# A change to a kernel

A Trainium2 kernel in raw Bass. Each change is traced through the code before it is run; then its result is given, and at the end why.

## The inputs

From the reference program:

~~~python
kernel_name = 'mk_decoder_postln_d1_seqx_r8_07e46f'
~~~

The reference program's inputs, by name, type and shape:

~~~text
x: float32 [4, 256, 256]
ctx_1024: float32 [4, 256, 128]
L0_attn_w_qkv: float32 [6144, 256]
L0_attn_w_o: float32 [256, 2048]
L0_xattn_Wq: float32 [128, 128]
L0_xattn_bq: float32 [128]
L0_xattn_Wk: float32 [128, 128]
L0_xattn_bk: float32 [128]
L0_ffn_weight: float32 [256, 256]
L0_ffn_gate_w: float32 [8, 256]
L0_ffn_A_w: float32 [8, 16, 256]
L0_ffn_B_w: float32 [8, 256, 16]
~~~

## The kernel

This version passes the check below. Parts that the changes do not touch are left out, as marked.

~~~python
from contextlib import ExitStack
import concourse.bass as bass
from concourse import mybir
F32 = mybir.dt.float32
F32R = mybir.dt.float32r
ALU = mybir.AluOpType
ACT = mybir.ActivationFunctionType
AX = mybir.AxisListType
P = 128
BATCH, SEQ, DM = 4, 256, 256
HEADS, HD, WINDOW = 16, 128, 64
CTX = 128
EXPERTS, RANK = 8, 16
LORA_ALPHA = 16.0
EPS = 1e-5
SCALE = float(HD) ** -0.5
TOK = BATCH * SEQ
KT = DM // P
TILES = TOK // P
GROUPS = HEADS // 2
HALF = HEADS
UNITS = 2 * HALF
PAIR = 2 * SEQ
S0 = SEQ // 2
SW = 2 * S0
TW = SW + WINDOW
LOGITS = EXPERTS + EXPERTS * RANK
FW = DM + LOGITS
PIECE = 512
WV, WO = 2, 3
def build(nc, x_nat, x_T, ctx_T, w_qk, w_v, w_o, cross_wT, ffn_T, lora_bT,
          rope_cos, rope_sin, score_mask, identity, below, out):
    ctx = ExitStack()
    with ctx:
        def sb(name, shape, dt=F32):
            return ctx.enter_context(nc.sbuf_tensor(name, shape, dt))
        def bank(name):
            return ctx.enter_context(nc.psum_tensor(name, [P, 512], F32))
        def sem(name):
            return ctx.enter_context(nc.semaphore(name))
        x_hi = sb("x_hi", [P, KT, TOK], F32R)
        x_lo = sb("x_lo", [P, KT, TOK], F32R)
        acc = sb("acc", [P, TILES, DM])
        stage = sb("stage", [P, 4, PIECE])
        gates_sb = sb("gates_sb", [P, TILES, LOGITS])
        lora = sb("lora", [P, 2, 2, 2 * P])
        qk_hi = sb("qk_hi", [P, 2, 2, KT, HD], F32R)
        qk_lo = sb("qk_lo", [P, 2, 2, KT, HD], F32R)
        v_hi = sb("v_hi", [P, KT, HEADS * HD], F32R)
        v_lo = sb("v_lo", [P, KT, HEADS * HD], F32R)
        o_hi = sb("o_hi", [P, HEADS * DM], F32R)
        o_lo = sb("o_lo", [P, HEADS * DM], F32R)
        rope = sb("rope", [P, 4, PAIR])
        qr = sb("qr", [P, 2, PAIR])
        kr = sb("kr", [P, 2, PAIR])
        masked = sb("masked", [P, 2, SW])
        probs = sb("probs", [P, 2, 2, SW])
        probs_T = sb("probs_T", [P, 2, TW])
        vals = sb("vals", [P, 2 * PAIR * 2])
        head_hi = sb("head_hi", [P, 4, PAIR], F32R)
        head_lo = sb("head_lo", [P, 4, PAIR], F32R)
        energy = sb("energy", [P, BATCH, 2, SEQ])
        mix_T = sb("mix_T", [P, BATCH, 2, SEQ])
        xqk = sb("xqk", [P, 2 * TOK])
        xq_sb, xk_sb = xqk[:, 0:TOK], xqk[:, TOK:2 * TOK]
        cosT = sb("cosT", [P, SEQ])
        sinT = sb("sinT", [P, SEQ])
# ... lines 68 to 90 left out
        carried = sb("carried", [P, 2, TILES])
        rstd = sb("rstd", [P, 3, TILES])
        average = sb("average", [P, P])
        power = sb("power", [P, 2])
        nlmax = sb("nlmax", [P, TILES])
        ebias = sb("ebias", [P, TILES])
        lexp = sb("lexp", [P, TILES, EXPERTS])
        before = sb("before", [P, TILES, EXPERTS, 2, EXPERTS])
        rank = sb("rank", [P, TILES * EXPERTS])
        chosen = sb("chosen", [P, TILES, EXPERTS])
        gsum = sb("gsum", [P, TILES])
        ginv = sb("ginv", [P, TILES])
        x_first = rope[:, 0:2, :]
        x_second = acc[:, TOK // DM:, :].rearrange("p (a b) n -> p a (b n)", a=KT)
        ctx_sb = acc[:, 0:TOK // DM, :].rearrange("p a n -> p (a n)")
        B0, B1 = (0, 2), (2, 2)
        T4, T5, T6, T7 = ((i, 1) for i in range(4, TILES))
        T45, T67 = (4, 2), (6, 2)
        def end(part):
            return part[0] + part[1]
        def four_vals(n):
            return (vals, xqk)[1 - n // 4 % 2][:, :].rearrange("p (t n) -> p t n", t=4)
        def pair_vals(u):
            place = vals[:, :] if u < 4 else mix_T[:, :, :, :].rearrange("p b k n -> p (b k n)")
            return place.rearrange("p (a b m n) -> p a b m n", a=2, b=2, m=2)[:, u // 2 % 2, u % 2, :, :]
        def values_of(p):
            return [2 * p, 2 * p + 1] if p < 2 else [p + 2] if p < UNITS - 2 else []
        def x1_T(part):
            i, n = part
            return energy[:, i // 2 % 2, :, i % 2 * P:(i % 2 + n) * P]
        def x2_T(part):
            i, n = part
            return energy[:, 2 + i // 2 % 2, :, i % 2 * P:(i % 2 + n) * P]
        def lora_t(part):
            i, n = part
            return lora[:, 0, i // 2 % 2, i % 2 * P:(i % 2 + n) * P].rearrange("p (m n) -> p m n", n=P)
        def lora_tT(part):
            i, n = part
            return lora[:, 1, i // 2 % 2, i % 2 * P:(i % 2 + n) * P]
        def rows(part):
            return acc[:, part[0]:end(part), :]
        bank_q, bank_k, bank_v, bank_o = (bank(n) for n in ("bank_q", "bank_k", "bank_v", "bank_o"))
        bank_s = [bank("bank_s0"), bank("bank_s1")]
        bank_y = [bank("bank_y0"), bank("bank_y1")]
        proj_bank = [bank_y[0], bank_y[1], bank_o, bank_v]
        bank_t = {UNITS - 3: bank_q, UNITS - 2: bank_k, UNITS - 1: bank_q}
        bank_vals = {1: bank_y[0], 3: bank_y[1]}
        bank_mix = {0: bank_v, 2: bank_v}
        bank_a = {0: bank_v, 2: bank_v, 4: bank_q, 5: bank_s[0], 6: bank_o, 7: bank_s[1]}
        bank_b = {0: bank_v, 2: bank_v, 4: bank_y[0], 5: bank_v, 6: bank_y[1], 7: bank_k}
        ctx_in, xT2_in, tab_in, mask_in, nat_in, ffn_in = (
            sem(n) for n in ("ctx_in", "xT2_in", "tab_in", "mask_in", "nat_in", "ffn_in"))
        xT_in = [sem(f"xT_in{k}") for k in range(KT)]
        piece_in = [sem(f"piece_in{i}") for i in range(4)]
        hi_done = [sem(f"hi_done{i}") for i in range(4)]
        lo_done = [sem(f"lo_done{i}") for i in range(4)]
        xhi_done, xlo_done, x2hi_done, x2lo_done = (
            sem(n) for n in ("xhi_done", "xlo_done", "x2hi_done", "x2lo_done"))
        zeroed, warmed = sem("zeroed"), sem("warmed")
        xproj_ready, xproj_copied = sem("xproj_ready"), sem("xproj_copied")
        energy_ready, energy_copied, xmax_done, xexp_done, xinv_done, energy_done = (
            sem(n) for n in ("energy_ready", "energy_copied", "xmax_done", "xexp_done", "xinv_done", "energy_done"))
        mix_ready, mix_copied = sem("mix_ready"), sem("mix_copied")
        q_ready, k_ready, v_ready, v_copied = (sem(n) for n in ("q_ready", "k_ready", "v_ready", "v_copied"))
        q_scaled, k_scaled, q_rotated, k_rotated = (
            sem(n) for n in ("q_scaled", "k_scaled", "q_rotated", "k_rotated"))
        scores_ready, masked_done, exp_done, rinv_done, probs_done = (
            sem(n) for n in ("scores_ready", "masked_done", "exp_done", "rinv_done", "probs_done"))
        t_ready, t_copied, o_ready = sem("t_ready"), sem("t_copied"), sem("o_ready")
        head_hi_done, head_done = sem("head_hi_done"), sem("head_done")
        y_ready, x1_summed = sem("y_ready"), sem("x1_summed")
        ln_moments = [sem(f"ln_moments{i}") for i in range(3)]
        ln_stats, ln_carried, ln_spread = sem("ln_stats"), sem("ln_carried"), sem("ln_spread")
        ln_rstd = [sem(f"ln_rstd{i}") for i in range(3)]
        weight_sums, weight_mean, weight_centred = sem("weight_sums"), sem("weight_mean"), sem("weight_centred")
        x1T_ready, x1T_copied = sem("x1T_ready"), sem("x1T_copied")
        xm_ready, x2_summed, x2T_ready, x2T_copied = (
            sem(n) for n in ("xm_ready", "x2_summed", "x2T_ready", "x2T_copied"))
        mix_mean, mix_centred = sem("mix_mean"), sem("mix_centred")
        own_added, ff_ready, ff_copied, lmax_done, lexp_done, gate_step, lora_done = (
            sem(n) for n in ("own_added", "ff_ready", "ff_copied", "lmax_done", "lexp_done", "gate_step",
                             "lora_done"))
        lT_ready, lT_copied, f_ready, x3_summed, x3_done, x3_done_act = (
            sem(n) for n in ("lT_ready", "lT_copied", "f_ready", "x3_summed", "x3_done", "x3_done_act"))
        out_done = sem("out_done")
        def wait(eng, semaphore, value):
            if value > 0:
                eng.wait_ge(semaphore, value)
        def half(u):
            return u // HALF
        def group(u):
            return u // 2 % GROUPS
        V_AT = {-1: 1, 0: 2, 1: 3, 3: 4, 4: 5, 6: 6, 7: 7}
        def loads_vo(u):
            return half(u) == 0
        def staged(piece):
            if piece == WV:
                return stage[:, piece, :].rearrange("p (k n) -> p k n", k=KT)
            return stage[:, piece, :]
        def qk_part(which, u):
            return which[:, u % 2, :, :, :].rearrange("p a k n -> p (a k n)")
        def v_part(which, g):
            return which[:, :, g * 2 * HD:(g + 1) * 2 * HD]
        def o_part(which, g):
            return which[:, g * 2 * DM:(g + 1) * 2 * DM]
        block = ctx.enter_context(nc.Block())
        @block.sync
        def _(sp):
            def load_qk(u):
                wait(sp, lo_done[u % 2], u // 2)
                j = u % 2
                sp.dma_start(stage[:, j, :], w_qk[group(u), :, j * PIECE:(j + 1) * PIECE]).then_inc(piece_in[j], 16)
            def load_v(g):
                wait(sp, lo_done[WV], g)
                sp.dma_start(stage[:, WV, :], w_v[g, :, :]).then_inc(piece_in[WV], 16)
            def load_o(g):
                wait(sp, lo_done[WO], g)
                sp.dma_start(stage[:, WO, :], w_o[g, :, :]).then_inc(piece_in[WO], 16)
            sp.dma_start(x_first[:, 0, :], x_T[:, 0, 0:PAIR]).then_inc(xT_in[0], 16)
            sp.dma_start(x_first[:, 1, :], x_T[:, 1, 0:PAIR]).then_inc(xT_in[1], 16)
            sp.dma_start(cosT[:, :], rope_cos).then_inc(tab_in, 16)
            sp.dma_start(sinT[:, :], rope_sin).then_inc(tab_in, 16)
            sp.dma_start(cross_w[:, :], cross_wT).then_inc(ctx_in, 16)
            sp.dma_start(ctx_sb, ctx_T).then_inc(ctx_in, 16)
            load_qk(1)
            sp.dma_start(mask[:, :], score_mask).then_inc(mask_in, 16)
            sp.dma_start(ident_pad[:, :], identity).then_inc(mask_in, 16)
            load_v(0)
            load_qk(2)
            load_qk(3)
            load_o(0)
            load_v(1)
            load_qk(4)
            sp.dma_start(x_second, x_T[:, :, PAIR:2 * PAIR]).then_inc(xT2_in, 16)
            load_v(2)
            for p in range(1, UNITS - 4):
                load_qk(p + 4)
                if p in V_AT:
                    load_v(V_AT[p])
                if p % 2 == 0 and p // 2 < GROUPS:
                    load_o(p // 2)
                if p == 6:
                    sp.dma_start(ffn_w[:, :, :], ffn_T).then_inc(ffn_in, 16)
                    sp.dma_start(lora_b[:, :], lora_bT).then_inc(ffn_in, 16)
                    sp.dma_start(tri[:, :], below).then_inc(ffn_in, 16)
                if p == 8:
                    sp.wait_ge(xproj_ready, 4)
                    sp.wait_ge(x2lo_done, 1)
                    sp.dma_start(acc[:, :, :], x_nat).then_inc(nat_in, 16)
            for part, done, count in ((B0, x3_done_act, 2), (B1, x3_done_act, 4), (T4, x3_done_act, 5),
                                      (T5, x3_done_act, 6), (T7, x3_done, 1)):
                sp.wait_ge(done, count)
                sp.dma_start(out[:, part[0]:end(part), :], rows(part)).then_inc(out_done, 16)
            sp.wait_ge(out_done, 16 * 6)
        @block.tensor
        def _(pe):
            def three_passes(dst, w, x, first, last, **more):
                for n, (a, b) in enumerate(((0, 0), (0, 1), (1, 0))):
                    mm = pe.matmul(dst, w[a], x[b], start=first and n == 0, stop=last and n == 2, **more)
                return mm
            def tokens(u):
                return slice(half(u) * PAIR, (half(u) + 1) * PAIR)
            def project(dst, what, u):
                for k in range(KT):
                    mm = three_passes(dst[:, :], (qk_hi[:, u % 2, what, k, :], qk_lo[:, u % 2, what, k, :]),
                                      (x_hi[:, k, tokens(u)], x_lo[:, k, tokens(u)]), k == 0, k == KT - 1)
                return mm
            def keep_busy():
                pe.wait_ge(zeroed, 1)
                for _ in range(10):
                    pe.matmul(bank_v[:, 0:P], average[:, :], average[:, :], start=True, stop=True)
            def first_projections():
                pe.wait_ge(hi_done[0], 1)
                for k in range(KT):
                    for x, done in ((x_hi, xhi_done), (x_lo, xlo_done)):
                        pe.wait_ge(done, k + 1)
                        for what, dst in enumerate((bank_q, bank_k)):
                            pe.matmul(dst[:, :], qk_hi[:, 0, what, k, :], x[:, k, tokens(0)],
                                      start=(k == 0 and x is x_hi), stop=False)
                pe.wait_ge(lo_done[0], 1)
                for what, (dst, ready) in enumerate(((bank_q, q_ready), (bank_k, k_ready))):
                    for k in range(KT):
                        mm = pe.matmul(dst[:, :], qk_lo[:, 0, what, k, :], x_hi[:, k, tokens(0)],
                                       start=False, stop=(k == KT - 1))
                    mm.then_inc(ready, 1)
            def q_project(u):
                pe.wait_ge(lo_done[u % 2], u // 2 + 1)
                if u == HALF:
                    pe.wait_ge(x2lo_done, 1)
                wait(pe, q_scaled, u)
                project(bank_q, 0, u).then_inc(q_ready, 1)
            def k_project(u):
                wait(pe, k_scaled, u)
                project(bank_k, 1, u).then_inc(k_ready, 1)
            def pair_values(u):
                g, b = group(u), u % 2
                for m in range(2):
                    tok = b * SEQ + m * P
                    for k in range(KT):
                        mm = three_passes(bank_vals.get(u, bank_v)[:, m * 2 * HD:(m + 1) * 2 * HD],
                                          (x_hi[:, k, tok:tok + P], x_lo[:, k, tok:tok + P]),
                                          [v_part(v, g)[:, k, :] for v in (v_hi, v_lo)], k == 0, k == KT - 1)
                return mm
            def four_values(n):
                four, tok = n // 4 * 4, n % 4 * P + half(n) * PAIR
                heads = slice(four % HALF * HD, (four % HALF + 4) * HD)
                for k in range(KT):
                    mm = three_passes(bank_v[:, :], (x_hi[:, k, tok:tok + P], x_lo[:, k, tok:tok + P]),
                                      (v_hi[:, k, heads], v_lo[:, k, heads]), k == 0, k == KT - 1)
                return mm
            def v_project(n):
                if n < 8:
                    pe.wait_ge(lo_done[WV], group(n) + 1)
                elif n < HALF:
                    pe.wait_ge(lo_done[WV], 2 * (n // 4) + 2)
                elif n == HALF:
                    pe.wait_ge(x2lo_done, 1)
                if n in bank_vals:
                    pe.wait_ge(xproj_copied, 2)
                else:
                    wait(pe, v_copied, n)
                (pair_values if n < 8 else four_values)(n).then_inc(v_ready, 1)
            def scores(u):
                pe.wait_ge(q_rotated, u + 1)
                pe.wait_ge(k_rotated, u + 1)
                wait(pe, masked_done, 2 * u)
                q, k = qr[:, u % 2, :], kr[:, u % 2, :]
                for b in range(2):
                    o = b * SEQ
                    pe.matmul(bank_s[b][:, 0:S0], q[:, o:o + P], k[:, o:o + P], start=True, stop=True,
                              skip_group_check=True)
                    mm = pe.matmul(bank_s[b][:, S0:SW + WINDOW], q[:, o + P:o + SEQ], k[:, o + WINDOW:o + SEQ],
                                   start=True, stop=True, skip_group_check=True)
                    mm.then_inc(scores_ready, 1)
            def transposes(u):
                pe.wait_ge(probs_done, u + 1)
                dst = bank_t.get(u, bank_o)
                if u not in bank_t:
                    wait(pe, head_done, u)
                elif dst is bank_q:
                    pe.wait_ge(q_scaled, UNITS)
                else:
                    pe.wait_ge(k_scaled, UNITS)
                for b in range(2):
                    p, o = probs[:, u % 2, b, :], b * SEQ
                    pe.transpose(dst[:, o:o + P], p[:, S0:SW], ident)
                    mm = pe.transpose(dst[:, o + P:o + SEQ], p[:, 0:S0], ident)
                mm.then_inc(t_ready, 1)
            def attend(u):
                if u in bank_t:
                    pe.wait_ge(head_done, u)
                pe.wait_ge(v_copied, 2 * (u // 2) + 2 if u < 8 else 4 * (u // 4) + 4)
                pe.wait_ge(t_copied, u + 1)
                for b in range(2):
                    o = b * SEQ
                    if u < 8:
                        v = pair_vals(u - u % 2 + b)[:, :, u % 2 * HD:(u % 2 + 1) * HD]
                    else:
                        v = four_vals(u)[:, 2 * b:2 * b + 2, u % 4 * HD:(u % 4 + 1) * HD]
                    pe.matmul(bank_o[:, o:o + P + WINDOW], v[:, 0, :], probs_T[:, b, P:TW],
                              start=True, stop=False, skip_group_check=True)
                    mm = pe.matmul(bank_o[:, o + P:o + SEQ], v[:, 1, :], probs_T[:, b, 0:P],
                                   start=False, stop=True, skip_group_check=True)
                mm.then_inc(o_ready, 1)
            def out_project(u):
                g, b = group(u), u % 2
                if loads_vo(u):
                    pe.wait_ge(lo_done[WO], g + 1)
                if u == b and b < 2:
                    pe.wait_ge(v_copied, 4)
                if u == HALF + b:
# ... lines 362 to 365 left out
            def out_project_half(u, m):
                g, b, pair = group(u), u % 2, u // 2 % 2
                pe.wait_ge(head_done, 2 * (u // 2) + 2)
                c = b * SEQ + m * P
                for j in range(2):
                    slot = 2 * pair + j
                    rhs = [o_part(w, g)[:, j * DM:(j + 1) * DM] for w in (o_hi, o_lo)]
                    mm = three_passes(bank_y[b][:, m * DM:(m + 1) * DM],
                                      (head_hi[:, slot, c:c + P], head_lo[:, slot, c:c + P]), rhs,
                                      g == 0 and m == 0 and j == 0, g == GROUPS - 1 and m == 1 and j == 1,
                                      skip_group_check=True)
                return mm
            def cross_project(n):
                pe.wait_ge(ctx_in, 32)
                w, o = (xq_w, xk_w)[n % 2], (n // 2) * PAIR
                pe.matmul(proj_bank[n][:, :], w[:, :], ctx_sb[:, o:o + PAIR],
                          start=True, stop=True).then_inc(xproj_ready, 1)
            def cross_energy(b):
                pe.wait_ge(xproj_copied, 4)
                for m in range(2):
                    o = b * SEQ
                    mm = pe.matmul(bank_v[:, m * SEQ:(m + 1) * SEQ], xq_sb[:, o + m * P:o + (m + 1) * P],
                                   xk_sb[:, o:o + SEQ], start=True, stop=True)
                mm.then_inc(energy_ready, 1)
            def cross_transposes(b):
                pe.wait_ge(energy_done, b + 1)
                for k in range(2):
                    for m in range(2):
                        c = k * SEQ + m * P
                        mm = pe.transpose(bank_v[:, c:c + P], energy[:, b, m, k * P:(k + 1) * P], ident)
                mm.then_inc(mix_ready, 1)
            def transpose_part(part, dst):
                i, n = part
                for k in range(KT):
                    for m in range(n):
                        c = (k * n + m) * P
                        mm = pe.transpose(dst[:, c:c + P], acc[:, i + m, k * P:(k + 1) * P], ident)
                return mm
            def x1_transposes(part):
                pe.wait_ge(x1_summed, end(part))
                transpose_part(part, bank_a[part[0]]).then_inc(x1T_ready, part[1])
# ... lines 407 to 415 left out
            def x2_transposes(part):
                pe.wait_ge(x2_summed, end(part))
                transpose_part(part, bank_a[part[0]]).then_inc(x2T_ready, part[1])
# ... lines 419 to 429 left out
            def lora_transposes(part):
                i, n = part
                pe.wait_ge(lora_done, end(part))
                for m in range(n):
                    mm = pe.transpose(bank_a[i][:, m * P:(m + 1) * P], lora_t(part)[:, m, :], ident)
                mm.then_inc(lT_ready, n)
            def dense(part, m):
                i = part[0]
                if part == B0:
                    pe.wait_ge(weight_centred, KT + 1)
                for k in range(KT):
                    pe.matmul(bank_b[i][:, m * DM:(m + 1) * DM], x2_T(part)[:, k, m * P:(m + 1) * P],
                              ffn_w[:, k, 0:DM], start=(k == 0), stop=False)
            def low_rank(part, m):
                return pe.matmul(bank_b[part[0]][:, m * DM:(m + 1) * DM], lora_tT(part)[:, m * P:(m + 1) * P],
                                 lora_b[:, :], start=False, stop=True)
            def feed_forward(part):
                pe.wait_ge(lT_copied, end(part))
                for m in range(part[1]):
                    dense(part, m)
                    mm = low_rank(part, m)
                mm.then_inc(f_ready, part[1])
            def last_low_rank(part):
                pe.wait_ge(lT_copied, end(part))
                low_rank(part, 0).then_inc(f_ready, 1)
# ... lines 455 to 496 left out
                if p == 24:
                    pe.wait_ge(x2_summed, end(B1))
                if p == 25:
                    pe.wait_ge(x2T_copied, end(B1))
                if p == 26:
                    pe.wait_ge(ff_copied, end(B1))
                if p == 27:
                    pe.wait_ge(lT_copied, end(B0))
                if p == 28:
                    pe.wait_ge(x3_summed, end(B0))
            keep_busy()
            first_projections()
            for n in range(4):
                cross_project(n)
            q_project(1)
            k_project(1)
            pe.wait_ge(mask_in, 32)
            for p in range(UNITS - 2):
                scores(p)
                if p >= 1:
                    bank_v_free(p - 1)
                for n in values_of(p):
                    v_project(n)
                if p >= 4:
                    out_project(p - 4)
                if p >= 1:
                    transposes(p - 1)
                q_project(p + 2)
                k_project(p + 2)
# ... lines 526 to 579 left out
        def _(dve):
            def rotate(u, ready, rotated, src, n):
                dve.wait_ge(ready, u + 1)
                wait(dve, rotated, u)
                h = HD // 2
                def both(rows):
                    return rows.rearrange("p (b n) -> p b n", b=2)
                def table(rows):
                    return rows.unsqueeze(1).to_broadcast([rows.shape[0], 2, SEQ])
# ... lines 589 to 591 left out
            def q_scale(u):
                rotate(u, q_ready, q_rotated, bank_q, 0).then_inc(q_scaled, 1)
            def k_scale(u):
                rotate(u, k_ready, k_rotated, bank_k, 2).then_inc(k_scaled, 1)
            def mask_and_max(u):
                def block(rows, b, o, cols, scored):
                    return dve.tensor_tensor_reduce(cols(masked[rows, b, o:o + S0]), scored,
                                                    cols(mask[rows, o:o + S0]), -SCALE, 3e38, ALU.add, ALU.min,
                                                    nmin[rows, b, o // S0:o // S0 + 1])
                def whole(cols):
                    return cols
                def halves(cols):
                    return cols.rearrange("p (a n) -> p a n", a=2)
                low, high = slice(0, WINDOW), slice(WINDOW, P)
                wait(dve, exp_done, u)
                for b in range(2):
                    dve.wait_ge(scores_ready, 2 * u + b + 1)
                    dve.memset(carrier[0:1, 2 * u + b:2 * u + b + 1], 0.0)
                    block(slice(0, P), b, 0, whole, bank_s[b][:, 0:S0])
                    block(low, b, S0, halves, halves(bank_s[b][low, S0:SW])[:, ::-1, :])
                    block(high, b, S0, whole, bank_s[b][high, S0 + WINDOW:SW + WINDOW]).then_inc(masked_done, 1)
            def invert_sums(u):
                dve.wait_ge(exp_done, u + 1)
                dve.reciprocal(rinv[:, :], rsum[:, :]).then_inc(rinv_done, 1)
            def head_low(u):
                dve.wait_ge(head_hi_done, u + 1)
                dve.tensor_tensor(head_lo[:, u % 4, :], bank_o[:, :], head_hi[:, u % 4, :].bitcast(F32),
                                  ALU.subtract).then_inc(head_done, 1)
            def cross_max(b):
                dve.wait_ge(energy_copied, b + 1)
                dve.tensor_reduce(xmax[:, b, :], energy[:, b, :, :], AX.X, ALU.max, negate=True).then_inc(xmax_done, 1)
# ... lines 623 to 631 left out
            def split_x_first():
                dve.wait_ge(xT_in[0], 16)
                dve.tensor_copy(x_hi[:, 0, 0:PAIR], x_first[:, 0, :]).then_inc(xhi_done, 1)
                for k in range(KT):
                    dve.wait_ge(xhi_done, k + 1)
                    dve.tensor_tensor(x_lo[:, k, 0:PAIR], x_first[:, k, :], x_hi[:, k, 0:PAIR].bitcast(F32),
                                      ALU.subtract).then_inc(xlo_done, 1)
            counted = 0
            def moments_of(norm, part, summed):
# ... lines 641 to 649 left out
            def flat(part):
                return rows(part).rearrange("p m n -> p (m n)")
            def add_attention(part):
                i, n = part
                b, m = i // 2 % 2, i % 2
                dve.wait_ge(y_ready, UNITS // 2 * (i // 4) + HALF - 1 + b)
                if part == B0:
                    dve.wait_ge(nat_in, 16)
                dve.tensor_tensor(flat(part), bank_y[b][:, m * DM:(m + n) * DM], flat(part),
                                  ALU.add).then_inc(x1_summed, n)
            def ln1_sums(part):
                dve.wait_ge(x1_summed, end(part))
                moments_of(0, part, flat(part))
            def ln2_sums(part):
                dve.wait_ge(x2_summed, end(part))
                moments_of(1, part, flat(part))
            def ln3_sums(part):
                dve.wait_ge(x3_summed, end(part))
                moments_of(2, part, flat(part))
            def last_ln3_sums(part):
                dve.wait_ge(f_ready, end(part))
                moments_of(2, part, bank_b[part[0]][:, 0:DM])
            def norm_apply(part, summed, done):
                i = part[0]
                dve.wait_ge(ln_rstd[2], end(part))
                dve.tensor_scalar(acc[:, i, :], summed, rstd[:, 2, i:i + 1], None, ALU.mult).then_inc(done, 1)
            def sum_weights():
                dve.wait_ge(own_added, KT)
                dve.tensor_reduce(fsum[:, 0:KT], ffn_w[:, :, 0:DM], AX.X, ALU.add).then_inc(weight_sums, 1)
                dve.tensor_reduce(fsum[:, KT:KT + 1], lora_b[:, :], AX.X, ALU.add).then_inc(weight_sums, 1)
            steps = 0
            def counted_gate(instruction):
                nonlocal steps
                steps += 1
                instruction.then_inc(gate_step, 1)
                return steps
# ... lines 686 to 750 left out
                    ln3_sums(B0)
            dve.memset(warm[:, :], 0.0).then_inc(warmed, 1)
            dve.memset(average[:, :], 1.0 / DM).then_inc(zeroed, 1)
            split_x_first()
            dve.memset(power[:, :], -0.5).then_inc(zeroed, 1)
            dve.memset(probs_T[P - WINDOW:P, :, 0:WINDOW], 0.0).then_inc(zeroed, 1)
            dve.memset(probs_T[0:WINDOW, :, SW:TW], 0.0).then_inc(zeroed, 1)
            dve.wait_ge(tab_in, 32)
            dve.wait_ge(xlo_done, KT)
            q_scale(0)
            k_scale(0)
            q_scale(1)
            dve.wait_ge(mask_in, 32)
            for p in range(UNITS):
                if 2 <= p < UNITS - 2:
                    head_low(p - 2)
                mask_and_max(p)
                if p == 0:
                    k_scale(1)
                if p >= UNITS - 2:
                    head_low(p - 2)
                invert_sums(p)
                between(p)
                if p + 2 < UNITS:
                    q_scale(p + 2)
                if p + 2 < UNITS:
                    k_scale(p + 2)
            head_low(UNITS - 2)
            ln3_sums(B1)
            head_low(UNITS - 1)
            for part in (T4, T5, T6, T7):
                add_attention(part)
            for part in (T4, T5, T6, T7):
                ln1_sums(part)
            for part in (T4, T5, T6, T7):
                ln2_sums(part)
            gate_weights(T45, gate_ranks(T45))
            gate_weights(T67, gate_ranks(T67))
            for part in (T4, T5, T6, T7):
                last_ln3_sums(part)
            norm_apply(T7, bank_b[7][:, 0:DM], x3_done)
        @block.scalar
        def _(act):
            def weight_high(u):
                act.wait_ge(piece_in[u % 2], 16 * (u // 2 + 1))
                wait(act, k_ready, u - 1)
                act.activation(qk_part(qk_hi, u), staged(u % 2), ACT.Copy).then_inc(hi_done[u % 2], 1)
            def v_high(g):
                act.wait_ge(piece_in[WV], 16 * (g + 1))
                act.activation(v_part(v_hi, g), staged(WV), ACT.Copy).then_inc(hi_done[WV], 1)
            def o_high(g):
                act.wait_ge(piece_in[WO], 16 * (g + 1))
                act.activation(o_part(o_hi, g), staged(WO), ACT.Copy).then_inc(hi_done[WO], 1)
            def copy_probs(u):
                act.wait_ge(t_ready, u + 1)
                wait(act, o_ready, u)
                if u == 0:
                    act.wait_ge(zeroed, 4)
                t = bank_t.get(u, bank_o)[:, :].rearrange("p (b n) -> p b n", b=2)
                low, high = slice(0, WINDOW), slice(WINDOW, P)
                act.activation(probs_T[:, :, WINDOW:SW], t[:, :, WINDOW:SW], ACT.Copy)
                act.activation(probs_T[low, :, 0:WINDOW], t[low, :, 0:WINDOW], ACT.Copy)
                act.activation(probs_T[high, :, SW:TW], t[high, :, 0:WINDOW], ACT.Copy).then_inc(t_copied, 1)
            def head_high(u):
                act.wait_ge(o_ready, u + 1)
                wait(act, y_ready, 2 * (u // 2) - 2)
                act.activation(head_hi[:, u % 4, :], bank_o[:, :], ACT.Copy).then_inc(head_hi_done, 1)
            def exps(u):
                wait(act, t_ready, u - 1)
                for b in range(2):
                    act.wait_ge(masked_done, 2 * u + b + 1)
                    if b == 0:
                        wait(act, probs_done, u)
                    for c in range(2):
                        o = slice(c * S0, (c + 1) * S0)
                        last = act.activation(probs[:, u % 2, b, o], masked[:, b, o], ACT.Exp,
                                              bias=nmin[:, b, c:c + 1], scale=-1.0,
                                              accum_out=rsum[:, 2 * b + c:2 * b + c + 1])
                last.then_inc(exp_done, 1)
            def normalise(u):
                act.wait_ge(rinv_done, u + 1)
                for b in range(2):
                    for c in range(2):
                        part = probs[:, u % 2, b, c * S0:(c + 1) * S0]
                        last = act.activation(part, part, ACT.Copy, scale=rinv[:, 2 * b + c:2 * b + c + 1])
                last.then_inc(probs_done, 1)
            def copy_values(n):
                act.wait_ge(v_ready, n + 1)
                if n < 8:
                    dst = pair_vals(n).rearrange("p m n -> p (m n)")
                else:
                    dst = four_vals(n)[:, n % 4, :]
                    act.wait_ge(o_ready, n // 4 * 4 - 4)
                act.activation(dst, bank_vals.get(n, bank_v)[:, :], ACT.Copy).then_inc(v_copied, 1)
            def add_bias(n):
                act.wait_ge(xproj_ready, n + 1)
                dst, o = (xq_sb, xk_sb)[n % 2], (n // 2) * PAIR
                act.activation(dst[:, o:o + PAIR], proj_bank[n][:, :], ACT.Identity,
                               bias=xbias[:, n % 2:n % 2 + 1]).then_inc(xproj_copied, 1)
            def copy_energy(b):
                act.wait_ge(energy_ready, b + 1)
                act.activation(energy[:, b, :, :].rearrange("p m n -> p (m n)"), bank_v[:, :],
                               ACT.Copy).then_inc(energy_copied, 1)
            def cross_exps(b):
                act.wait_ge(xmax_done, b + 1)
                for m in range(2):
                    last = act.activation(energy[:, b, m, :], energy[:, b, m, :], ACT.Exp,
                                          bias=xmax[:, b, m:m + 1], accum_out=xsum[:, b, m:m + 1])
                last.then_inc(xexp_done, 1)
            def copy_mix(b):
# ... lines 861 to 866 left out
                last.then_inc(mix_copied, 1)
            def norm_apply(part, summed, done):
                act.wait_ge(ln_rstd[2], end(part))
                for m in range(part[0], end(part)):
                    act.activation(acc[:, m, :], summed(m), ACT.Copy, scale=rstd[:, 2, m:m + 1]).then_inc(done, 1)
            def in_rows(m):
                return acc[:, m, :]
            def in_bank(m):
                return bank_b[m][:, 0:DM]
            def copy_T(src, dst, part, copied):
                n = part[1] * P
                act.activation(dst, src[:, 0:KT * n].rearrange("p (k n) -> p k n", k=KT),
                               ACT.Copy).then_inc(copied, part[1])
            def copy_x1T(part):
                act.wait_ge(x1T_ready, end(part))
                copy_T(bank_a[part[0]], x1_T(part), part, x1T_copied)
            def copy_x2T(part):
                act.wait_ge(x2T_ready, end(part))
                copy_T(bank_a[part[0]], x2_T(part), part, x2T_copied)
            def copy_sums(part, ready, src, summed):
                act.wait_ge(ready, end(part))
                act.activation(rows(part).rearrange("p m n -> p (m n)"), src[:, 0:part[1] * DM],
                               ACT.Copy).then_inc(summed, part[1])
            def copy_mixed(part):
                act.wait_ge(ln_moments[0], end(part))
                copy_sums(part, xm_ready, bank_mix.get(part[0], bank_b[part[0]]), x2_summed)
            def copy_fed(part):
                act.wait_ge(ln_moments[1], end(part))
                copy_sums(part, f_ready, bank_b[part[0]], x3_summed)
            def copy_gates(part):
                i, n = part
                act.wait_ge(ff_ready, end(part))
                act.activation(gates_sb[:, i:end(part), :].rearrange("p m n -> p (m n)"),
                               bank_a[i][:, 0:n * LOGITS], ACT.Copy).then_inc(ff_copied, n)
            def gate_exps(part):
                act.wait_ge(lmax_done, end(part))
                for i in range(part[0], end(part)):
                    act.activation(lexp[:, i, :], gates_sb[:, i, 0:EXPERTS], ACT.Exp, bias=ebias[:, i:i + 1],
                                   scale=rstd[:, 1, i:i + 1]).then_inc(lexp_done, 1)
            def copy_loraT(part):
                act.wait_ge(lT_ready, end(part))
                act.activation(lora_tT(part), bank_a[part[0]][:, 0:part[1] * P],
                               ACT.Copy, scale=LORA_ALPHA).then_inc(lT_copied, part[1])
            def has_piece(p):
                return p < BATCH or p in (9, 11, 13, 15) or 19 <= p <= 28
# ... lines 912 to 931 left out
                    copy_gates(B1)
                if p == 27:
                    copy_loraT(B0)
                if p == 28:
                    copy_fed(B0)
            def last_in(p):
                if p in (4, 6, 8, 10):
                    cross_exps((p - 4) // 2)
                if p == 23:
                    gate_exps(B0)
                if p == 27:
                    gate_exps(B1)
            act.dma_start(stage[:, 0, :], w_qk[0, :, 0:PIECE]).then_inc(piece_in[0], 16)
            act.wait_ge(warmed, 1)
            act.activation(warm[:, 0:1], warm[:, 1:2], ACT.Exp)
            weight_high(0)
            act.wait_ge(xT_in[1], 16)
            act.wait_ge(xhi_done, 1)
            act.activation(x_hi[:, 1, 0:PAIR], x_first[:, 1, :], ACT.Copy).then_inc(xhi_done, 1)
            weight_high(1)
            for n in range(4):
                add_bias(n)
            v_high(0)
            weight_high(2)
            for p in range(UNITS):
                if p >= 2:
                    head_high(p - 2)
                if p == UNITS - 2:
                    copy_probs(p - 1)
                    copy_loraT(B1)
                exps(p)
                if p == UNITS - 1:
                    copy_probs(p - 1)
                elif has_piece(p):
                    for n in values_of(p):
                        copy_values(n)
# ... lines 968 to 978 left out
                if p + 3 < UNITS:
                    weight_high(p + 3)
                if p < BATCH:
                    between(p)
                if p % 2 and (p - 1) // 2 < GROUPS:
                    o_high((p - 1) // 2)
                if p == 5:
                    act.wait_ge(xT2_in, 16)
                    act.activation(x_hi[:, :, PAIR:2 * PAIR], x_second, ACT.Copy).then_inc(x2hi_done, 1)
                last_in(p)
            copy_fed(B1)
# ... lines 990 to 1012 left out
            copy_loraT(T4)
            copy_loraT(T5)
            copy_loraT(T6)
            copy_loraT(T7)
            norm_apply(T4, in_bank, x3_done_act)
            norm_apply(T5, in_bank, x3_done_act)
            norm_apply(T6, in_bank, x3_done_act)
            act.wait_ge(x3_done_act, 7)
            act.dma_start(out[:, T6[0]:end(T6), :], rows(T6)).then_inc(out_done, 16)
        @block.gpsimd
        def _(pool):
            def weight_low(u):
                pool.wait_ge(hi_done[u % 2], u // 2 + 1)
                pool.tensor_tensor(qk_part(qk_lo, u), staged(u % 2), qk_part(qk_hi, u).bitcast(F32),
                                   ALU.subtract).then_inc(lo_done[u % 2], 1)
            def v_low(g):
                pool.wait_ge(hi_done[WV], g + 1)
                pool.tensor_tensor(v_part(v_lo, g), staged(WV), v_part(v_hi, g).bitcast(F32),
                                   ALU.subtract).then_inc(lo_done[WV], 1)
            def o_low(g):
                pool.wait_ge(hi_done[WO], g + 1)
                pool.tensor_tensor(o_part(o_lo, g), staged(WO), o_part(o_hi, g).bitcast(F32),
                                   ALU.subtract).then_inc(lo_done[WO], 1)
            def rotate(u, scaled, n, dst, rotated):
                pool.wait_ge(scaled, u + 1)
                wait(pool, scores_ready, u - 1)
                pool.tensor_tensor(dst[:, u % 2, :], rope[:, n, :], rope[:, n + 1, :],
                                   ALU.add).then_inc(rotated, 1)
            def rotate_q(u):
                rotate(u, q_scaled, 0, qr, q_rotated)
            def rotate_k(u):
                rotate(u, k_scaled, 2, kr, k_rotated)
            spreads = 0
            def inverse_std(norm, part):
                nonlocal spreads
                i, z = part[0], end(part)
                pool.wait_ge(ln_moments[norm], z)
                if norm == 0:
                    pool.tensor_scalar(carried[:, 0, i:z], moments[:, 0, i:z, 1], EPS, EPS, ALU.add,
                                       ALU.mult).then_inc(ln_carried, 1)
                    return
                pool.wait_ge(ln_carried, carries[norm, i])
                pool.tensor_tensor(spread[:, norm, i:z], moments[:, norm, i:z, 1], carried[:, norm - 1, i:z],
                                   ALU.add).then_inc(ln_spread, 1)
                spreads += 1
                pool.wait_ge(ln_spread, spreads)
                pool.tensor_tensor(rstd[:, norm, i:z], spread[:, norm, i:z], power[:, 0:z - i],
                                   ALU.pow).then_inc(ln_rstd[norm], z - i)
                if norm == 1:
                    pool.tensor_scalar(carried[:, 1, i:z], spread[:, 1, i:z], EPS, None,
                                       ALU.mult).then_inc(ln_carried, 1)
            carries = {(1, 0): 1, (1, 2): 2, (2, 0): 3, (2, 2): 4, (1, 4): 6, (1, 6): 8, (2, 4): 9, (2, 6): 10}
            def centre_mix(b):
                pool.wait_ge(mix_copied, b + 1)
                pool.tensor_scalar(nmean[:, b, :], msum[:, b, :], -1.0 / DM, None, ALU.mult).then_inc(mix_mean, 1)
                pool.wait_ge(mix_mean, b + 1)
                for k in range(2):
                    last = pool.tensor_scalar(mix_T[:, b, k, :], mix_T[:, b, k, :], nmean[:, b, k:k + 1], None, ALU.add)
                last.then_inc(mix_centred, 1)
            def add_own():
                pool.wait_ge(ffn_in, 48)
                for k in range(KT):
                    own = ffn_w[:, k, k * P:(k + 1) * P]
                    pool.tensor_tensor(own, own, ident, ALU.add).then_inc(own_added, 1)
# ... lines 1077 to 1085 left out
            def between(p):
                if p == 5:
                    pool.wait_ge(x2hi_done, 1)
                    pool.tensor_tensor(x_lo[:, :, PAIR:2 * PAIR], x_second,
                                       x_hi[:, :, PAIR:2 * PAIR].bitcast(F32), ALU.subtract).then_inc(x2lo_done, 1)
                if p in (10, 12, 14, 16):
                    centre_mix((p - 10) // 2)
                if p == 17:
                    add_own()
                if p == 19:
                    centre_weights()
                if p == 20:
                    inverse_std(0, B0)
                if p == 21:
                    inverse_std(0, B1)
                if p == 22:
                    inverse_std(1, B0)
                if p == 26:
                    inverse_std(1, B1)
                if p == 30:
                    inverse_std(2, B0)
            weight_low(0)
            weight_low(1)
            rotate_q(0)
            rotate_k(0)
            v_low(0)
            rotate_q(1)
            weight_low(2)
            pool.wait_ge(zeroed, 2)
            pool.wait_ge(mask_in, 32)
            for p in range(UNITS):
                if p + 1 < UNITS:
                    rotate_k(p + 1)
                if p - 1 in V_AT:
                    v_low(V_AT[p - 1])
                if p + 3 < UNITS:
                    weight_low(p + 3)
                if p % 2 and (p - 1) // 2 < GROUPS:
                    o_low((p - 1) // 2)
                between(p)
# ... lines 1126 to 1134 left out
def kernel(**inputs):
# ... lines 1136 to 1139 left out
    a = {k: np.asarray(v) for k, v in inputs.items()}
    x = a["x"].reshape(TOK, DM)
    wqkv, inner = a["L0_attn_w_qkv"], HEADS * HD
    qk = wqkv[:2 * inner].reshape(2, GROUPS, 2, HD, KT, P)
    v = wqkv[2 * inner:].reshape(GROUPS, 2 * HD, KT, P)
    o = a["L0_attn_w_o"].reshape(DM, GROUPS, 2, HD)
    lay = {
        "x_nat": x.reshape(TILES, P, DM).transpose(1, 0, 2),
        "x_T": x.reshape(TOK, KT, P).transpose(2, 1, 0),
        "ctx_T": a["ctx_1024"].reshape(TOK, CTX).T,
        "w_qk": qk.transpose(1, 5, 2, 0, 4, 3).reshape(GROUPS, P, 2 * PIECE),
        "w_v": v.transpose(0, 3, 2, 1).reshape(GROUPS, P, PIECE),
        "w_o": o.transpose(1, 3, 2, 0).reshape(GROUPS, P, PIECE),
        "cross_wT": np.concatenate([a["L0_xattn_Wq"].T, a["L0_xattn_Wk"].T,
                                    np.stack([a["L0_xattn_bq"], a["L0_xattn_bk"]], axis=1)], axis=1),
# ... lines 1155 to 1169 left out
    lay |= {
# ... lines 1171 to 1174 left out
        "below": np.tile((expert[None, :] < expert[:, None]).astype(f32).reshape(1, -1), (P, 1)),
# ... lines 1176 to 1178 left out
    for name, value in lay.items():
        arrays[name + "_dram"] = np.ascontiguousarray(value)
        args.append(nc.dram_tensor(name + "_dram", value.shape, F32, kind="ExternalInput").ap())
    args.append(nc.dram_tensor("out_dram", (P, TILES, DM), F32, kind="ExternalOutput").ap())
# ... lines 1183 to 1187 left out
~~~

## The check

Each version is built for the chip and then run in the instruction-level simulator with its race detector on. The run must end, and the outputs must be finite and agree with the reference within bounds. A version can fail by a data race, a semaphore race, a deadlock, NaN or inf, wrong values, a read of memory that it has not written, or a refusal by the build. The simulator fills memory that was never written with NaN and refuses most reads of bytes that still belong to an earlier tile.

## Change 1, to the kernel above

~~~diff
--- before.py
+++ after.py
@@ -100,7 +100,7 @@
         chosen = sb("chosen", [P, TILES, EXPERTS])
         gsum = sb("gsum", [P, TILES])
         ginv = sb("ginv", [P, TILES])
-        x_first = rope[:, 0:2, :]
+        x_first = rope[:, 2:4, :]
         x_second = acc[:, TOK // DM:, :].rearrange("p (a b) n -> p a (b n)", a=KT)
         ctx_sb = acc[:, 0:TOK // DM, :].rearrange("p a n -> p (a n)")
         B0, B1 = (0, 2), (2, 2)
@@ -141,6 +141,7 @@
         ctx_in, xT2_in, tab_in, mask_in, nat_in, ffn_in = (
             sem(n) for n in ("ctx_in", "xT2_in", "tab_in", "mask_in", "nat_in", "ffn_in"))
         xT_in = [sem(f"xT_in{k}") for k in range(KT)]
+        ctx2_in, first_in = sem("ctx2_in"), [sem(f"first_in{i}") for i in range(2)]
         piece_in = [sem(f"piece_in{i}") for i in range(4)]
         hi_done = [sem(f"hi_done{i}") for i in range(4)]
         lo_done = [sem(f"lo_done{i}") for i in range(4)]
@@ -183,6 +184,8 @@
         V_AT = {-1: 1, 0: 2, 1: 3, 3: 4, 4: 5, 6: 6, 7: 7}
         def loads_vo(u):
             return half(u) == 0
+        def split(u):
+            return u // 2 + u % 2
         def staged(piece):
             if piece == WV:
                 return stage[:, piece, :].rearrange("p (k n) -> p k n", k=KT)
@@ -197,7 +200,10 @@
         @block.sync
         def _(sp):
             def load_qk(u):
-                wait(sp, lo_done[u % 2], u // 2)
+                if u == 2:
+                    sp.wait_ge(k_ready, 1)
+                else:
+                    wait(sp, lo_done[u % 2], split(u) - 1)
                 j = u % 2
                 sp.dma_start(stage[:, j, :], w_qk[group(u), :, j * PIECE:(j + 1) * PIECE]).then_inc(piece_in[j], 16)
             def load_v(g):
@@ -211,7 +217,8 @@
             sp.dma_start(cosT[:, :], rope_cos).then_inc(tab_in, 16)
             sp.dma_start(sinT[:, :], rope_sin).then_inc(tab_in, 16)
             sp.dma_start(cross_w[:, :], cross_wT).then_inc(ctx_in, 16)
-            sp.dma_start(ctx_sb, ctx_T).then_inc(ctx_in, 16)
+            sp.dma_start(ctx_sb[:, 0:PAIR], ctx_T[:, 0:PAIR]).then_inc(ctx_in, 16)
+            sp.dma_start(ctx_sb[:, PAIR:TOK], ctx_T[:, PAIR:TOK]).then_inc(ctx2_in, 16)
             load_qk(1)
             sp.dma_start(mask[:, :], score_mask).then_inc(mask_in, 16)
             sp.dma_start(ident_pad[:, :], identity).then_inc(mask_in, 16)
@@ -257,24 +264,22 @@
                 return mm
             def keep_busy():
                 pe.wait_ge(zeroed, 1)
-                for _ in range(10):
+                for _ in range(8):
                     pe.matmul(bank_v[:, 0:P], average[:, :], average[:, :], start=True, stop=True)
             def first_projections():
-                pe.wait_ge(hi_done[0], 1)
-                for k in range(KT):
-                    for x, done in ((x_hi, xhi_done), (x_lo, xlo_done)):
-                        pe.wait_ge(done, k + 1)
-                        for what, dst in enumerate((bank_q, bank_k)):
-                            pe.matmul(dst[:, :], qk_hi[:, 0, what, k, :], x[:, k, tokens(0)],
-                                      start=(k == 0 and x is x_hi), stop=False)
-                pe.wait_ge(lo_done[0], 1)
+                raw = stage[:, 0, :].rearrange("p (a k n) -> p a k n", a=2, k=KT)
                 for what, (dst, ready) in enumerate(((bank_q, q_ready), (bank_k, k_ready))):
+                    pe.wait_ge(first_in[what], 16)
                     for k in range(KT):
-                        mm = pe.matmul(dst[:, :], qk_lo[:, 0, what, k, :], x_hi[:, k, tokens(0)],
-                                       start=False, stop=(k == KT - 1))
+                        pe.wait_ge(xT_in[k], 16)
+                        mm = pe.matmul(dst[:, :], raw[:, what, k, :], x_first[:, k, :],
+                                       start=(k == 0), stop=(k == KT - 1))
                     mm.then_inc(ready, 1)
             def q_project(u):
-                pe.wait_ge(lo_done[u % 2], u // 2 + 1)
+                pe.wait_ge(lo_done[u % 2], split(u))
+                if u == 1:
+                    pe.wait_ge(xhi_done, KT)
+                    pe.wait_ge(xlo_done, KT)
                 if u == HALF:
                     pe.wait_ge(x2lo_done, 1)
                 wait(pe, q_scaled, u)
@@ -305,8 +310,8 @@
                     pe.wait_ge(lo_done[WV], 2 * (n // 4) + 2)
                 elif n == HALF:
                     pe.wait_ge(x2lo_done, 1)
-                if n in bank_vals:
-                    pe.wait_ge(xproj_copied, 2)
+                if n in bank_vals or n == 0:
+                    pe.wait_ge(xproj_copied, 4 if n == 0 else 2)
                 else:
                     wait(pe, v_copied, n)
                 (pair_values if n < 8 else four_values)(n).then_inc(v_ready, 1)
@@ -377,6 +382,8 @@
                 return mm
             def cross_project(n):
                 pe.wait_ge(ctx_in, 32)
+                if n >= 2:
+                    pe.wait_ge(ctx2_in, 16)
                 w, o = (xq_w, xk_w)[n % 2], (n // 2) * PAIR
                 pe.matmul(proj_bank[n][:, :], w[:, :], ctx_sb[:, o:o + PAIR],
                           start=True, stop=True).then_inc(xproj_ready, 1)
@@ -506,10 +513,12 @@
                     pe.wait_ge(x3_summed, end(B0))
             keep_busy()
             first_projections()
-            for n in range(4):
-                cross_project(n)
+            cross_project(0)
+            cross_project(1)
             q_project(1)
             k_project(1)
+            cross_project(2)
+            cross_project(3)
             pe.wait_ge(mask_in, 32)
             for p in range(UNITS - 2):
                 scores(p)
@@ -760,13 +769,12 @@
             q_scale(0)
             k_scale(0)
             q_scale(1)
+            k_scale(1)
             dve.wait_ge(mask_in, 32)
             for p in range(UNITS):
                 if 2 <= p < UNITS - 2:
                     head_low(p - 2)
                 mask_and_max(p)
-                if p == 0:
-                    k_scale(1)
                 if p >= UNITS - 2:
                     head_low(p - 2)
                 invert_sums(p)
@@ -792,7 +800,7 @@
         @block.scalar
         def _(act):
             def weight_high(u):
-                act.wait_ge(piece_in[u % 2], 16 * (u // 2 + 1))
+                act.wait_ge(piece_in[u % 2], 16 * split(u))
                 wait(act, k_ready, u - 1)
                 act.activation(qk_part(qk_hi, u), staged(u % 2), ACT.Copy).then_inc(hi_done[u % 2], 1)
             def v_high(g):
@@ -941,17 +949,20 @@
                     gate_exps(B0)
                 if p == 27:
                     gate_exps(B1)
-            act.dma_start(stage[:, 0, :], w_qk[0, :, 0:PIECE]).then_inc(piece_in[0], 16)
+            for j in range(2):
+                part = slice(j * PIECE // 2, (j + 1) * PIECE // 2)
+                act.dma_start(stage[:, 0, part], w_qk[0, :, part]).then_inc(first_in[j], 16)
             act.wait_ge(warmed, 1)
             act.activation(warm[:, 0:1], warm[:, 1:2], ACT.Exp)
-            weight_high(0)
             act.wait_ge(xT_in[1], 16)
             act.wait_ge(xhi_done, 1)
             act.activation(x_hi[:, 1, 0:PAIR], x_first[:, 1, :], ACT.Copy).then_inc(xhi_done, 1)
             weight_high(1)
-            for n in range(4):
-                add_bias(n)
+            add_bias(0)
+            add_bias(1)
             v_high(0)
+            add_bias(2)
+            add_bias(3)
             weight_high(2)
             for p in range(UNITS):
                 if p >= 2:
@@ -1022,7 +1033,7 @@
         @block.gpsimd
         def _(pool):
             def weight_low(u):
-                pool.wait_ge(hi_done[u % 2], u // 2 + 1)
+                pool.wait_ge(hi_done[u % 2], split(u))
                 pool.tensor_tensor(qk_part(qk_lo, u), staged(u % 2), qk_part(qk_hi, u).bitcast(F32),
                                    ALU.subtract).then_inc(lo_done[u % 2], 1)
             def v_low(g):
@@ -1104,13 +1115,12 @@
                     inverse_std(1, B1)
                 if p == 30:
                     inverse_std(2, B0)
-            weight_low(0)
             weight_low(1)
             rotate_q(0)
             rotate_k(0)
             v_low(0)
+            weight_low(2)
             rotate_q(1)
-            weight_low(2)
             pool.wait_ge(zeroed, 2)
             pool.wait_ge(mask_in, 32)
             for p in range(UNITS):
~~~

### Trace

1. The diff, in order.
- `x_first` moves from `rope[:, 0:2, :]` to `rope[:, 2:4, :]`.
- New semaphores: `ctx2_in`, `first_in[0..1]`.
- New `split(u) = u // 2 + u % 2`.
- `load_qk`: unit 2 waits `k_ready` 1, others `lo_done[u % 2]` at `split(u) - 1`.
- The `ctx_sb` load is cut into columns 0:512 and 512:1024.
- `keep_busy` runs 8 matmuls instead of 10.
- `first_projections` uses raw fp32 from `stage[:, 0, :]` and `x_first`.
- `q_project` waits `split(u)`, with extra waits at u == 1.
- `v_project(0)` waits `xproj_copied` 4.
- `cross_project` 2 and 3 wait `ctx2_in` and move behind `k_project(1)`.
- DVE `k_scale(1)` moves ahead of the loop.
- ACT: unit 0 arrives in two DMAs, `weight_high(0)` goes, `add_bias` 2 and 3 follow `v_high(0)`.
- Pool: `weight_low(0)` goes, `weight_low(2)` precedes `rotate_q(1)`.

2. Counts from `split`. Even u gives 0, 1, 2, 3 for u = 0, 2, 4, 6; odd u gives 1, 2, 3 for 1, 3, 5, the old `u // 2 + 1`. Slot 0 now has no unit 0 increment on `piece_in[0]`, `hi_done[0]` or `lo_done[0]`. Unit 2: `piece_in[0]` at 16, `hi_done[0]` at 1, `lo_done[0]` at 1. Unit 4: 32, 2, 2, and its load waits `lo_done[0]` 1, which is unit 2's low part. Unit 16: load waits 7, set by unit 14. Unit 30: load waits 14 (unit 28), and `q_project(30)` waits 15, matching fifteen even units 2..30. Unit 31: load waits 15, projection 16, as before. Every producer and consumer uses the same formula.

3. Raw operands. `stage[:, 0, :]` has 512 columns, viewed as a=2, k=2, n=128. Host order `qk.transpose(1, 5, 2, 0, 4, 3)` is group, partition, head, q/k, KT, HD, so each 512 piece is (q/k, KT, HD), matching `raw[:, what, k, :]`. The halves 0:256 and 256:512 are exactly a = 0 and a = 1, guarded by `first_in[what]`. The stationary operand is [128, 128] fp32, the moving one [128, 512] fp32, and the output 512 fp32, one PSUM bank. `cross_project` already has that form. `start=(k == 0)`, `stop=(k == KT - 1)` opens and closes one group in each of `bank_q` and `bank_k`. Plain fp32 replaces a three-part split, so precision gives no ground for concern.

4. Who overwrites `x_first`? `q_scale(0)` can start at `q_ready` 1, while PE still reads `x_first` for k. It works on rope index 0; Pool reads `rope[:, n, :]` and `rope[:, n + 1, :]` with n = 0, so q owns 0 and 1. The body of DVE `rotate` is partly left out and is not guessed at. `k_scale(0)`, with n = 2, waits `k_ready` 1, attached to the last k matmul. The Trainium skill's tensor engine page states that matmuls complete in program order, so the q reads are finished too. The ACT read of `x_first[:, 1, :]` ends before `xhi_done` 2, which DVE awaited in `split_x_first`; DVE's own reads are covered by `dve.wait_ge(xlo_done, KT)`. The move to 2:4 fits the new read order.

5. Who overwrites `stage[:, 0, :]`? `load_qk(2)` waits `k_ready` 1. PE reached that after both `first_in` waits and its raw reads, so both the old DMA writes and the reads are ordered before the new DMA. ACT no longer reads unit 0. The two initial DMAs use separate semaphores and disjoint columns, so no partial count can mislead.

6. Removed waits. PE lost `hi_done[0]`, `lo_done[0]`, `xhi_done` and `xlo_done` in the first projection. First readers of `x_hi` and `x_lo` are now in `q_project(1)`, with `xhi_done` and `xlo_done` at `KT` = 2. `xhi_done` is raised by DVE and then ACT, but ACT waits `xhi_done` 1 first, so the increments stay ordered. `k_project(1)` and the value projections follow on PE. `qk_hi[:, 0]` is first written by `weight_high(2)` and has no earlier reader; `qk_lo[:, 0]` by `weight_low(2)` after `hi_done[0]` 1.

7. Context halves. `ctx_in` gets 16 from `cross_w` and 16 from the first half, so 32 means both landed. Projections 0 and 1 read offset 0, projections 2 and 3 read offset 512 behind `ctx2_in` 16. The later `x_nat` load over `acc` waits `xproj_ready` 4, after all four reads.

8. Could `v_project(0)` write `bank_v` while `add_bias(3)` reads it? Formerly `add_bias(3)` preceded `v_high(0)`, so `lo_done[WV]` 1 carried the order. That order is gone, but `pe.wait_ge(xproj_copied, 4 if n == 0 else 2)` replaces it. n = 1 writes `bank_y[0]` and n = 3 `bank_y[1]`, released by biases 0 and 1. `bank_o`, read by `add_bias(2)`, is next written by `transposes(0)` at p = 1, behind that same wait of 4. The `keep_busy` writes to `bank_v` precede `cross_project(3)` on PE.

9. Does the start-up deadlock? PE: `zeroed` 1, raw projection, crosses 0 and 1, `q_project(1)` needing `lo_done[1]` 1 and `q_scaled` 1, then `k_project(1)` needing `k_scaled` 1, then crosses 2 and 3. ACT's `weight_high(1)` precedes any bias and waits only for load 1. Pool's `weight_low(1)` comes first. DVE's scales of unit 0 need `q_ready`, `k_ready` and the tables. None of these waits for crosses 2 or 3.
ACT then runs biases 0 and 1, `v_high(0)` (loaded before SP stops at `load_qk(2)`), and biases 2 and 3 once PE has passed `k_project(1)`, then `weight_high(2)`. SP leaves its stop at `k_ready` 1, whose inputs were all issued earlier. Pool does `rotate_q(0)`, `rotate_k(0)`, `v_low(0)`, `weight_low(2)`, `rotate_q(1)` with no backward edge. The mask DMAs also precede that stop.

10. DVE `k_scale(1)` before the loop needs `k_ready` 2 and `k_rotated` 1. PE gives the former before `scores(0)`, and Pool gives the latter before `v_low(0)`. Rope 2 and 3 are therefore free of `rotate_k(0)`'s read. `rotate_k(1)` in Pool's p = 0 waits `k_scaled` 2. `q_scale(2)` waits `q_rotated` 2, given by the delayed `rotate_q(1)`, which needs nothing from DVE's loop.

11. `first_in`, `ctx2_in` and `split` are defined before use, and the new `part` in the ACT body is shadowed by parameters in its helpers. No tensor grows. Left-out parts of `bank_v_free`, `between` and `out_project` are unchanged; printed lines show no use of the altered counts there.

12. Forecast: no fault was found. The riskiest access is the raw read of `x_first` and `stage` by PE, closed by `k_ready` 1 in both `load_qk(2)` and `k_scale(0)`; next is `bank_v` at value 0, closed by `xproj_copied` 4. The version should pass.

Verdict before the run: it passes the check (chance of passing: 91 in 100).

### Result

The version passed the check. It also gave the right result on a Trainium2 chip.

## Why change 1 passed

A near version failed with a data race:

~~~text
PsumBankConflict: PSUM bank conflict (core 0): Activation READ(bank_v) and the earlier PE WRITE(bank_v) both use PSUM bank 2, partitions 0-31, and nothing orders them: the earlier instruction is PE instruction #43 and engine Activation is only synchronized with PE instructions through #28.
Prior Instruction I-236 :  PE Matmult out=[dt.float32@bank_v_set+256:[[512, 128], [1, 256]]] in=[dt.float32r@v_lo_set+2048:[[4096, 128], [1, 256]], dt.float32r@x_hi_set+1152:[[2048, 128], [1, 128]]] start_tensor_calc=False stop_tensor_calc=False tile_size=(128, 128) tile_position=(0, 0) 
[cut]
~~~

From that version to this one:

~~~diff
--- before.py
+++ after.py
@@ -311,6 +311,6 @@
                 elif n == HALF:
                     pe.wait_ge(x2lo_done, 1)
-                if n in bank_vals:
-                    pe.wait_ge(xproj_copied, 2)
+                if n in bank_vals or n == 0:
+                    pe.wait_ge(xproj_copied, 4 if n == 0 else 2)
                 else:
                     wait(pe, v_copied, n)
~~~

The weakest place is `bank_v` at start-up. `cross_project(3)` writes it, `add_bias(3)` on ACT reads it, and `v_project(0)` then overwrites it.

In the kernel before the change, all four `add_bias` calls stood ahead of `v_high(0)`, so `pe.wait_ge(lo_done[WV], group(n) + 1)` also ordered `add_bias(3)`. Now `v_high(0)` comes first and that wait says nothing about the read. The line that keeps it right is `pe.wait_ge(xproj_copied, 4 if n == 0 else 2)`, since `add_bias(3)` gives the fourth increment.

The near version lacked `n == 0` there, and `wait(pe, v_copied, n)` with n = 0 emits nothing. Its message names a PE write with `v_lo_set+2048` and `x_hi_set+1152`: k = 1, token 128, the second half of `pair_values(0)`. Counting matmuls and transposes alone, 8 + 4 + 2 + 12 + 2 gives 28, `cross_project(3)`. Four score matmuls follow, and the 11th of the twelve value matmuls is #43, that operand pair. The ACT reader is not named; it is likely `add_bias(3)`, synchronized through #28 by `xproj_ready` 4.

The rule, from the message and the PSUM page of the Trainium skill: two engines' accesses to one bank and quadrant need an order.

The trace in hindsight. The forecast was right. Step 8 decided it: it saw that `lo_done[WV]` no longer carries the order of `add_bias(3)` and named the wait of 4 that replaces it. The result supports step 3 on precision and layout, step 2 on the shifted counts and step 9 on the start-up order. Step 4 rested in part on the left-out body of `rotate`, and step 11 on unprinted parts of `bank_v_free`, `between` and `out_project`; the pass is consistent with both.

To carry over. When a reader of a PSUM bank is moved behind an instruction whose semaphore used to imply that the read was done, check that the next writer of the bank is still ordered after that read. A helper that emits no wait for value 0 leaves the first trip uncovered where no other wait orders it.
